# A change to a kernel

A Trainium2 kernel in raw Bass. Each change is traced through the code before it is run; then its result is given, and at the end why.

## The inputs

From the reference program:

~~~python
kernel_name = 'mk_xattn_seq_d4_seqx_r8_eb9bf3'
~~~

The reference program's inputs, by name, type and shape:

~~~text
x: float32 [8, 100, 256]
ctx_1024: float32 [8, 1444, 128]
pos_1xS: int32 [1, 100]
mask_BxS2_bk0: bool [8, 1444]
mask_BxS_ik0: int32 [8, 100]
L0_xattn_ln_q_g: float32 [256]
L0_xattn_ln_q_b: float32 [256]
L0_xattn_Wq: float32 [256, 1024]
L0_xattn_Wkv: float32 [128, 2048]
L0_xattn_Wo: float32 [1024, 256]
L0_xattn_attn_gate: float32 [1]
L0_xattn_ln_ff_g: float32 [256]
L0_xattn_ln_ff_b: float32 [256]
L0_xattn_W1: float32 [256, 1024]
L0_xattn_W2: float32 [1024, 256]
L0_xattn_ff_gate: float32 [1]
L1_xattn_ln_in_w: float32 [256]
L1_xattn_ln_post_attn_w: float32 [256]
L1_xattn_ln_post_cross_w: float32 [256]
L1_xattn_v_qkv: float32 [256, 768]
L1_xattn_l_qkv: float32 [256, 768]
L1_xattn_v_dense: float32 [256, 256]
L1_xattn_l_dense: float32 [256, 256]
L1_xattn_cq_w: float32 [256, 128]
L1_xattn_ckv_w: float32 [128, 256]
L1_xattn_cdense_w: float32 [128, 256]
L1_xattn_v_gate: float32 [256, 688]
L1_xattn_v_up: float32 [256, 688]
L1_xattn_v_down: float32 [688, 256]
L1_xattn_l_gate: float32 [256, 688]
L1_xattn_l_up: float32 [256, 688]
L1_xattn_l_down: float32 [688, 256]
L2_xattn_W_mem: float32 [256, 128]
L2_xattn_W_gate: float32 [256, 512]
L2_xattn_b_gate: float32 [256]
L2_xattn_norm_w: float32 [256]
L3_xattn_W_mem: float32 [256, 128]
L3_xattn_W_gate: float32 [256, 512]
L3_xattn_b_gate: float32 [256]
L3_xattn_norm_w: float32 [256]
~~~

## The kernel

This version passes the check below. Parts that the changes do not touch are left out, as marked.

~~~python
import numpy as np
import concourse.bass as bass
from concourse import mybir
from contextlib import ExitStack
FP32 = mybir.dt.float32
FP32R = mybir.dt.float32r
U8 = mybir.dt.uint8
I32 = mybir.dt.int32
ALU = mybir.AluOpType
ACT = mybir.ActivationFunctionType
AX = mybir.AxisListType
P = 128
B, S, D = 8, 100, 256
T = B * S
HALF = T // 2
C = D // P
SK, DM = 1444, 128
HEADS = 16
DH0 = 64
F0 = 1024
HD1, CHD1 = 16, 8
FF1 = 688
FC1 = -(-FF1 // P)
BIG = 3.0e38
FMAX = 3.4e38
CHUNKS = 12
FULL = 10
TAIL = (SK - FULL * P) // 2
assert FULL * P + 2 * TAIL == SK
def chunk_rows(c):
    return P if c < FULL else TAIL
def chunk_start(c):
    return c * P if c < FULL else FULL * P + (c - FULL) * TAIL
PIECES = [(0, 512), (512, 1024), (1024, SK)]
WIDE = dict(groups=[[128] * 4, [128] * 3, [128] * 3, [128, 128, 64]],
            q_pieces=[(0, 3), (3, 6), (6, 8), (8, 11), (11, 14), (14, 16)],
            tiles=[[c] for c in range(CHUNKS)], ring=3,
            score_slots=8, exp_lag=1, rden_slot=1, rb_slot=8, c_slot=3, t_slot=3, n_slot=3, bias_slot=6)
NARROW = dict(groups=[[S]], q_pieces=[(0, 1)],
              tiles=[[0, 1, 2, 3], [4, 5, 6, 7], [8, 9], [10, 11]], ring=2,
              s_slots=(0, 0, 1), exp_lag=2, q_slot=3, rden_slot=0, rb_slot=3, c_slot=1, n_slot=2, t_slot=3)
ATTS = [dict(WIDE, kind=0, c_pieces=2), dict(WIDE, kind=1, c_pieces=1),
        dict(NARROW, kind=2, c_pieces=1), dict(NARROW, kind=3, c_pieces=1)]
def head_at(n):
    return 2 * n if n < HEADS // 2 else 2 * n - HEADS + 1
LEAD = 1024
def batch_counts(a):
    nu = sum(len(g) for g in a["groups"])
    ng, nt, nq = len(a["groups"]), len(a["tiles"]), len(a["q_pieces"])
    return dict(raw_t=16, raw_n=32, raw_m=16 if a["kind"] == 0 else 0, q_in=0 if a["kind"] == 1 else 16,
                t_hi=1, n_hi=1, t_lo=1, n_lo=1, bias=1 if a["kind"] == 0 else 0,
                qbd=1 if a["kind"] == 1 else 0, q_mm=nq, q_hi=nq, q_lo=nq,
                s_mm=3 * nu, s_neg=3 * nu, nmax=nu, p_exp=nu, rden=3 * ng, diag=ng,
                t_mm=ng * nt, pt_hi=ng * nt, pt_lo=ng * nt, pv_mm=ng * nt,
                rb_mm=ng, rb_sb=ng, o_ev=ng if ng > 1 else 2, c_mm=a["c_pieces"], c_ev=a["c_pieces"])
COUNTS = [batch_counts(a) for a in ATTS]
STARTED_BY = dict(sync=["raw_t", "raw_n", "raw_m", "q_in"],
                  vector=["t_hi", "n_hi", "bias", "q_lo", "s_neg", "nmax", "rden", "pt_lo", "o_ev"],
                  gpsimd=["t_lo", "n_lo", "qbd", "diag"],
                  scalar=["q_hi", "p_exp", "pt_hi", "rb_sb", "c_ev"],
                  tensor=["q_mm", "s_mm", "t_mm", "pv_mm", "rb_mm", "c_mm"])
def build_layers(nc, ins, out):
    ctx = ExitStack()
    with ctx:
        def sb(name, shape, dt=FP32):
            return ctx.enter_context(nc.sbuf_tensor(name, shape, dt))
        def sem(name):
            return ctx.enter_context(nc.semaphore(name))
        x = sb("x", [P, C, T])
        big = sb("big", [P, 8 * T])
        wide = sb("wide", [P, 7, SK])
        work = sb("work", [P, 8384])
        qhi = sb("qhi", [P, 2, 1664], FP32R)
        qlo = sb("qlo", [P, 2, 1664], FP32R)
        thi = sb("thi", [P, 2, SK], FP32R)
        tlo = sb("tlo", [P, 2, SK], FP32R)
        nhi = sb("nhi", [P, 2, CHUNKS, DM], FP32R)
        nlo = sb("nlo", [P, 2, CHUNKS, DM], FP32R)
        pt = sb("pt", [P, 3, 2, 512], FP32R)
        watt = sb("watt", [P, 2304])
        vec = sb("vec", [P, 23])
        ident = sb("ident", [P, P])
        ones_r = sb("ones_r", [P, P], FP32R)
        diag_hi = sb("diag_hi", [P, 4, P], FP32R)
        diag_lo = sb("diag_lo", [P, 4, P], FP32R)
        hmask8 = sb("hmask8", [P, 8])
        hmask16 = sb("hmask16", [P, HEADS])
        eps5 = sb("eps5", [P, 1])
        eps6 = sb("eps6", [P, 1])
        vm = sb("vm", [P, T])
        cossin = sb("cossin", [P, 2, S])
        late = sb("late", [P, SK // 4 + 7])
        tgate = sb("tgate", [P, 2])
        negmin3 = sb("negmin3", [P, 7, 3])
        negmax = sb("negmax", [P, 7])
        rdn_hi = sb("rdn_hi", [P, 7], FP32R)
        ps = ctx.enter_context(nc.psum_tensor("ps", [P, 8, 512], FP32))
        pthi, ptlo = pt[:, :, 0, :], pt[:, :, 1, :]
        ones = ones_r[:, :].bitcast(FP32)
        mask_u8 = late[:, 0:SK // 4].bitcast(U8)
        warm = late[:, SK // 4:SK // 4 + 1]
        rot = late[:, 0:P]
        causal = late[0:S, P:P + S]
        rstat = late[0:S, P + S:P + S + 6 * HEADS].rearrange("p (j n) -> p j n", j=2)
        raw = work[:, 0:1536]
        outT = work[:, 1536:3136]
        bias = work[:, 3136:6024].rearrange("p (j k) -> p j k", j=2)
        rbc = work[:, 6024:6536]
        den, rdn, rdn_lo = (work[:, 8136 + 7 * n:8143 + 7 * n] for n in range(3))
        qb = work[:, 6536:8136].rearrange("p (j k) -> p j k", j=2)
        raw_narrow = wide[:, 5:7, :].rearrange("p u k -> p (u k)")[:, 0:1536]
        xe = work[:, 1536:4736].rearrange("p (e c t) -> p e c t", e=2, c=C)
        xn = work[:, 4736:6336].rearrange("p (c t) -> p c t", c=C)
        xc = work[:, 1536:3136].rearrange("p (c t) -> p c t", c=C)
        rstd = work[:, 7136:7936]
        rmask = work[:, 6336:7136].rearrange("p (e t) -> p e t", e=2)
        vtok = work[0:S, 6336:8384].rearrange("p (b d) -> p b d", b=B)
        wflat = wide[:, :, :].rearrange("p u k -> p (u k)")
        wq = wflat[:, 0:2048].rearrange("p (c n) -> p c n", c=C)
        wo = wflat[:, 0:2048].rearrange("p (c n) -> p c n", c=8)
        w1 = wflat[:, 2048:4096].rearrange("p (c n) -> p c n", c=C)
        w2 = wflat[:, 4096:6144].rearrange("p (c n) -> p c n", c=8)
        wqkv = wflat[:, 6144:9216].rearrange("p (e c n) -> p e c n", e=2, c=C)
        wcq = wflat[:, 9216:9472].rearrange("p (c n) -> p c n", c=C)
        wdn1 = wflat[:, 0:1024].rearrange("p (e c n) -> p e c n", e=2, c=C)
        kbd = wflat[:, 1024:4224].rearrange("p (j h q) -> p j h q", j=2, h=HEADS)
        sself = wflat[0:S, 4224:7424].rearrange("p (j h q) -> p j h q", j=2, h=HEADS)
        wgu = wflat[:, 0:5504].rearrange("p (g e c n) -> p g e c n", g=2, e=2, c=C)
        wdown = wflat[:, 5504:8576].rearrange("p (e c n) -> p e c n", e=2, c=FC1)
        gsilu = wflat[:, 8576:9376].rearrange("p (j t) -> p j t", j=2)
        hgu = wflat[:, 9376:9776]
        wcd = wflat[:, 9776:10032]
        wk0 = watt[:, 0:1024].rearrange("p (c n) -> p c n", c=8)
        wv0 = watt[:, 1024:2048]
        wck = watt[:, 2048:2176]
        wcv = watt[:, 2176:2304]
        wcvh = watt[:, 0:2048].rearrange("p (h n) -> p h n", h=HEADS)
        wmem = [watt[:, o:o + 256].rearrange("p (c n) -> p c n", c=C) for o in (0, 1536)]
        wmemT = [watt[:, o:o + 256] for o in (256, 1792)]
        wgate = watt[:, 512:1536].rearrange("p (c n) -> p c n", c=4)
        big8 = big[:, :].rearrange("p (c t) -> p c t", c=8)
        qk = big[:, 0:4 * T].rearrange("p (c t) -> p c t", c=4)
        qsb = big[:, 4 * T:4 * T + 4 * S].rearrange("p (j c t) -> p j c t", j=2, c=C)
        ptself = big[0:S, 5 * T:7 * T].rearrange("p (h q) -> p h q", h=HEADS)
        ctok = big[0:S, 7 * T + 512:7 * T + 768]
        cq = big[:, 0:T]
        cT = big[:, T:2 * T]
        qbd1 = big[:, 4 * T:6 * T]
        hexp = big[:, 0:12 * HALF].rearrange("p (e c t) -> p e c t", e=2, c=FC1)
        mc = big[:, 0:2 * T].rearrange("p (c t) -> p c t", c=C)
        gate = big[:, 2 * T:4 * T].rearrange("p (c t) -> p c t", c=C)
        ctxT = xn
        rotated = work[:, 4736:5536].rearrange("p (j t) -> p j t", j=2)
        postab = wflat[0:S, 4096:4096 + 2 * P]
        pos_i = wflat[:, 4352:4452].bitcast(I32)
        pos_f = wflat[:, 4452:4552]
        pos_neg = wflat[:, 4552:4652]
        onehot = wflat[0:S, 4652:4752]
        tt_i = big[:, 0:T].bitcast(I32)
        tt_one = big[:, T:2 * T].rearrange("p (b s) -> p b s", b=B)
        VEC = {n: k for k, n in enumerate(
            ["ln_q_g", "ln_q_b", "ln_ff_g", "ln_ff_b", "ln_in", "ln_cross", "ln_post", "n2", "n3", "b2", "b3"])}
        def raw_ctx(l):
            return raw if len(ATTS[l]["groups"]) > 1 else raw_narrow
        def vcol(name, c):
            return vec[:, 2 * VEC[name] + c:2 * VEC[name] + c + 1]
        A = {n: sem(n) for names in STARTED_BY.values() for n in names}
        passed = {n: sem(f"passed_{n}") for n in ("loads", "scores")}
        load_consts = sem("load_consts")
        load_x = [sem("load_x_first"), sem("load_x_second")]
        load_w0 = sem("load_w0")
        load_wo = sem("load_wo")
        load_w12 = sem("load_w12")
        load_qkv = sem("load_qkv")
        load_w1att = sem("load_w1att")
        load_d1 = sem("load_d1")
        load_rot = sem("load_rot")
        load_cd = sem("load_cd")
        load_gu = sem("load_gu")
        load_down = sem("load_down")
        load_mem = sem("load_mem")
        load_gate = sem("load_gate")
        consts = sem("consts")
        mean_mm = sem("mean_mm")
        centred = sem("centred")
        squared = sem("squared")
        var_mm = sem("var_mm")
        std_ok = sem("std_ok")
        norm_step = sem("norm_step")
        norm_ok = sem("norm_ok")
        gates_ok = sem("gates_ok")
        DENSE = ["q0", "o0", "f1", "f2", "qk", "rt", "vt", "d1", "cq", "cd", "gu", "dn", "g2", "g3"]
        mm = {n: sem(f"{n}_mm") for n in DENSE}
        ev = {n: sem(f"{n}_ev") for n in DENSE}
        rt_s = sem("rt_s")
        xe_v = sem("xe_v")
        xe_l = sem("xe_l")
        gu_h = sem("gu_h")
        gu_silu = sem("gu_silu")
        pos_ok = sem("pos_ok")
        cossin_mm = sem("cossin_mm")
        cossin_ok = sem("cossin_ok")
        bias_zero = sem("bias_zero")
        gu_v = sem("gu_v")
        vm_step = sem("vm_step")
        wcv_step = sem("wcv_step")
        fuse = sem("fuse")
        rope = sem("rope")
        sa_kbd = sem("sa_kbd")
        sa_s = sem("sa_s")
        sa_m = sem("sa_m")
        sa_x = sem("sa_x")
        sa_sub = sem("sa_sub")
        sa_e = sem("sa_e")
        sa_den = sem("sa_den")
        sa_t = sem("sa_t")
        sa_pt = sem("sa_pt")
        sa_c = sem("sa_c")
        sa_ct = sem("sa_ct")
        sa_ctt = sem("sa_ctt")
        sa_out = sem("sa_out")
        wcv_ok = sem("wcv_ok")
        stored = sem("stored")
        base = [{n: LEAD + B * sum(COUNTS[m][n] for m in range(l)) for n in A} for l in range(5)]
        def at(l, name, i, j, k=0):
            n = COUNTS[l][name]
            return i * (2 * n) + (base[l][name] + j * n + k)
        def done(l, name):
            return base[l + 1][name]
        def wait(eng, l, name, i, j, k=0):
            eng.wait_ge(A[name], at(l, name, i, j, k))
        def carry_wait(eng, name):
            eng.sem_inc(passed[name], 1)
        def next_batch(i, j):
            return i, j + 1
        def q_batch(a, i, j):
            return (i, j + 1) if len(a["groups"]) > 1 else (i, j + 2)
        def plan(a, k, nxt, after_next=False):
            groups = a["groups"]
            if len(groups) == 1:
                return ([(a["s_slots"][j], ("s", 0, 0, j)) for j in range(3)] if nxt else []) + \
                    ([(a["q_slot"], ("q", 0))] if after_next else [])
            last = k == len(groups) - 1
            ng = 0 if last else k + 1
            items = [("s", ng, u, j) for u in range(len(groups[ng])) for j in range(3)] if nxt or not last else []
            q_items = [("q", x) for x in range(len(a["q_pieces"]))] if nxt else []
            if k == len(groups) - 2:
                items += q_items
            n = len(items)
            return [(m * a["score_slots"] // n, it) for m, it in enumerate(items)]
        def unit_index(a, g, u):
            return sum(len(x) for x in a["groups"][:g]) + u
        def unit_col(a, g, u):
            return sum(sum(x) for x in a["groups"][:g]) + sum(a["groups"][g][:u])
        def slot_of(a, g, u, j):
            odd = (g if len(a["groups"]) > 1 else j) % 2
            return 4 * odd + u
        def q_cols(a, x):
            h0, h1 = a["q_pieces"][x]
            return h0 * S, h1 * S
        def q_need(a, col):
            return next(x + 1 for x in range(len(a["q_pieces"])) if q_cols(a, x)[1] >= min(col, q_cols(a, len(a["q_pieces"]) - 1)[1]))
        def s_cols(a):
            return P if a["kind"] < 2 else S
        block = ctx.enter_context(nc.Block())
        @block.sync
        def _(sp):
            for n in STARTED_BY["sync"]:
                sp.sem_inc(A[n], LEAD)
            for t in range(2):
                sp.dma_start(x[:, :, t * HALF:(t + 1) * HALF], ins["xT"][:, :, t * HALF:(t + 1) * HALF])\
                  .then_inc(load_x[t], 16)
            for dst, src in [(vec[:, :], ins["vec"]), (ident[:, :], ins["ident"]),
                             (hmask8[:, :], ins["hmask8"]), (hmask16[:, :], ins["hmask16"]),
                             (tgate[:, :], ins["gates"].partition_broadcast(P)),
                             (postab, ins["postab"]), (pos_i, ins["pos"].partition_broadcast(P)),
                             (tt_i, ins["tt"].partition_broadcast(P))]:
                sp.dma_start(dst, src).then_inc(load_consts, 16)
            sp.dma_start(wq, ins["wq"]).then_inc(load_w0, 16)
            sp.dma_start(wk0, ins["wk0"]).then_inc(load_w0, 16)
            sp.dma_start(wv0, ins["wv0"]).then_inc(load_w0, 16)
            def attention_loads(l, ready=None, first=False):
                narrow = len(ATTS[l]["groups"]) == 1
                def load_ctxT(i, j):
                    wait(sp, l, "t_lo" if narrow else "n_lo", i, j - 1, 1)
                    carry_wait(sp, "loads")
                    sp.dma_start(raw[:, 0:SK], ins["ctxT"][bass.ds(sp.snap(i * 2 + j), 1), :, :]
                                 .rearrange("o p k -> p (o k)")).then_inc(A["raw_t"], 16)
                def load_queries(i, j):
                    b = sp.snap(i * 2 + j)
                    ready(i, j)
                    if narrow:
                        wait(sp, l, "q_mm", i, j, 0)
                    else:
                        wait(sp, l, "q_mm", i, j - 1, 0)
                    carry_wait(sp, "loads")
                    if l == 0:
                        sp.dma_start(qb[:, j % 2, :].rearrange("p (c t) -> p c t", c=8),
                                     big8[:, :, bass.ds(b * S, S)]).then_inc(A["q_in"], 16)
                    else:
                        sp.dma_start(qb[:, j % 2, 0:2 * S].rearrange("p (c t) -> p c t", c=C),
                                     x[:, :, bass.ds(b * S, S)]).then_inc(A["q_in"], 16)
                def load_mask(i, j):
                    wait(sp, l, "bias", i, j - 1, 1)
                    carry_wait(sp, "loads")
                    sp.dma_start(mask_u8, ins["mask"][bass.ds(sp.snap(i * 2 + j), 1), :].rearrange("o k -> (o k)")
                                 .partition_broadcast(P)).then_inc(A["raw_m"], 16)
                def load_ctx(i, j):
                    if narrow:
                        wait(sp, l, "n_lo", i, j - 1, 1)
                    else:
                        wait(sp, l, "t_lo", i, j, 1)
                    carry_wait(sp, "loads")
                    ctx_b = ins["ctx"][bass.ds(sp.snap(i * 2 + j), 1), :, :]
                    rawn = raw_ctx(l).rearrange("p (c d) -> p c d", c=CHUNKS)
                    sp.dma_start(rawn[:, 0:FULL, :], ctx_b[:, 0:FULL * P, :]
                                 .rearrange("o (c p) d -> p (o c) d", p=P)).then_inc(A["raw_n"], 16)
                    sp.dma_start(rawn[0:TAIL, FULL:CHUNKS, :], ctx_b[:, FULL * P:SK, :]
                                 .rearrange("o (c p) d -> p (o c) d", p=TAIL)).then_inc(A["raw_n"], 16)
                if first:
                    load_ctxT(0, 0)
                elif narrow:
                    load_queries(0, 0)
                    with sp.Fori(0, B // 2 - 1) as i:
                        for j in range(2):
                            load_ctxT(i, j + 1)
                            load_queries(i, j + 1)
                            load_ctx(i, j)
                    load_ctxT(B // 2 - 1, 1)
                    load_queries(B // 2 - 1, 1)
                    for j in range(2):
                        load_ctx(B // 2 - 1, j)
                else:
                    def rest_of(i, j):
                        if l == 0:
                            load_mask(i, j)
                        load_ctx(i, j)
                    def start_of(i, j):
                        load_ctxT(i, j)
                        if l == 0:
                            load_queries(i, j)
                    start_of(0, 0)
                    with sp.Fori(0, B // 2 - 1) as i:
                        for j in range(2):
                            rest_of(i, j)
                            start_of(i, j + 1)
                    rest_of(B // 2 - 1, 0)
                    start_of(B // 2 - 1, 1)
                    rest_of(B // 2 - 1, 1)
            sp.wait_ge(consts, 2)
            attention_loads(0, lambda i, j: sp.wait_ge(ev["q0"], 8 if isinstance(i, int) and (i, j) == (0, 0) else 16))
            sp.wait_ge(A["t_mm"], done(0, "t_mm") - CHUNKS)
            sp.dma_start(wo, ins["wo"]).then_inc(load_wo, 16)
            sp.dma_start(w1, ins["w1"]).then_inc(load_w12, 16)
            sp.wait_ge(A["t_mm"], done(0, "t_mm"))
            sp.dma_start(w2, ins["w2"]).then_inc(load_w12, 16)
            for e in range(2):
                sp.dma_start(wqkv[:, e, :, :], ins["qkv"][e]).then_inc(load_qkv, 16)
            sp.dma_start(wcq, ins["wcq"]).then_inc(load_qkv, 16)
            sp.wait_ge(A["bias"], done(0, "bias"))
            sp.dma_start(rot, ins["rot"]).then_inc(load_rot, 16)
            sp.dma_start(causal, ins["causal"]).then_inc(load_rot, 16)
            sp.wait_ge(A["c_mm"], done(0, "c_mm"))
            sp.dma_start(wck, ins["wck"]).then_inc(load_w1att, 16)
            sp.dma_start(wcv, ins["wcv"]).then_inc(load_w1att, 16)
            sp.wait_ge(mm["o0"], 4)
            for e in range(2):
                sp.dma_start(wdn1[:, e, :, :], ins["dense1"][e]).then_inc(load_d1, 16)
            attention_loads(1)
            sp.wait_ge(A["n_lo"], done(1, "n_lo"))
            attention_loads(2, first=True)
            sp.wait_ge(A["t_mm"], done(1, "t_mm") - CHUNKS)
            for g in range(2):
                for e in range(2):
                    sp.dma_start(wgu[:, g, e, :, :], ins["gu"][g, e]).then_inc(load_gu, 16)
            sp.wait_ge(A["t_mm"], done(1, "t_mm"))
            sp.dma_start(wcd, ins["wcd"]).then_inc(load_cd, 16)
            for e in range(2):
                sp.dma_start(wdown[:, e, 0:FC1 - 1, :], ins["down"][e, 0:(FC1 - 1) * P, :]
                             .rearrange("(c p) n -> p c n", p=P)).then_inc(load_down, 16)
                sp.dma_start(wdown[0:FF1 % P, e, FC1 - 1, :], ins["down"][e, (FC1 - 1) * P:FF1, :])\
                  .then_inc(load_down, 16)
            sp.wait_ge(A["c_mm"], done(1, "c_mm"))
            for l in (2, 3):
                sp.dma_start(wmem[l - 2], ins["wmem"][l - 2]).then_inc(load_mem, 16)
                sp.dma_start(wmemT[l - 2], ins["wmemT"][l - 2]).then_inc(load_mem, 16)
            for l in (2, 3):
                if l == 3:
                    sp.wait_ge(mm["g2"], 4)
                sp.dma_start(wgate, ins["wgate"][l - 2]).then_inc(load_gate, 16)
                def ready(i, j):
                    of_first = isinstance(i, int) and (i, j) == (0, 0)
                    if l == 2:
                        sp.wait_ge(ev["dn"], 2 if of_first else 4)
                    else:
                        sp.wait_ge(norm_ok, 14 if of_first else 16)
                attention_loads(l, ready)
                if l == 2:
                    attention_loads(3, first=True)
            for t in range(2):
                sp.wait_ge(norm_ok, 16 + 2 * t + 2)
                sp.dma_start(out[:, :, t * HALF:(t + 1) * HALF], x[:, :, t * HALF:(t + 1) * HALF]).then_inc(stored, 16)
            sp.wait_ge(stored, 32)
        @block.tensor
        def _(pe):
            for n in STARTED_BY["tensor"]:
                pe.sem_inc(A[n], LEAD)
            pe.sem_inc(sa_ctt, LEAD)
            pe.sem_inc(sa_s, LEAD)
            pe.sem_inc(sa_c, LEAD)
            def bank(t, m):
                return ps[:, 4 * t + m % 4, 0:HALF]
            def half(ap, t):
                return ap[:, t * HALF:(t + 1) * HALF]
            def mean(n, t):
                if n == 0:
                    pe.wait_ge(load_x[t], 16)
                    pe.wait_ge(consts, 1)
                else:
                    pe.wait_ge(ev["o0"], 2 * t + 2)
                for c in range(C):
                    last = pe.matmul(bank(t, 0), ones, half(x[:, c, :], t), start=c == 0, stop=c == C - 1)
                last.then_inc(mean_mm, 1)
            def var(n, t):
                pe.wait_ge(squared, 2 * n + t + 1)
                for c in range(C):
                    last = pe.matmul(bank(t, 1), ones, half(xn[:, c, :], t), start=c == 0, stop=c == C - 1)
                last.then_inc(var_mm, 1)
            def dense(name, tiles, operands, ready, between=None):
                for t in range(2):
                    ready(t)
                    for m in range(tiles):
                        if m >= 4:
                            pe.wait_ge(ev[name], t * tiles + m - 3)
                        if t == 1 and between:
                            between(m)
                        ops = operands(t, m)
                        rows = ops[0][0].shape[1]
                        for n, (w, v) in enumerate(ops):
                            last = pe.matmul(bank(t, m)[0:rows, :], w, v, start=n == 0, stop=n == len(ops) - 1)
                        last.then_inc(mm[name], 1)
            def gate_chunk(l, t, m):
                pe.wait_ge(load_gate, 16 * (l - 1))
                for n in range(4):
                    last = pe.matmul(bank(t, m), wgate[:, n, m * P:(m + 1) * P],
                                     half((x if n < 2 else mc)[:, n % 2, :], t), start=n == 0, stop=n == 3)
                last.then_inc(mm[f"g{l}"], 1)
            def attention(l):
                a = ATTS[l]
                groups, tiles, ring = a["groups"], a["tiles"], a["ring"]
# ... lines 451 to 478 left out
                def s_piece(i, j, g, u, jj):
# ... lines 480 to 495 left out
                    dst = ps[0:m, jj, 0:k1 - k0]
                    for r, (w, v) in enumerate([(qhi, thi), (qhi, tlo), (qlo, thi)]):
                        last = pe.matmul(dst, w[:, p, col:col + m], v[:, p, k0:k1], start=r == 0, stop=r == 2)
                    last.then_inc(A["s_mm"], 1)
                def t_tile(i, j, k, c):
# ... lines 501 to 506 left out
                    for ch in tiles[c]:
                        kr, ks = chunk_rows(ch), chunk_start(ch)
                        for u, rows in enumerate(groups[k]):
                            src = wide[0:rows, slot_of(a, k, u, j), ks:ks + kr]
                            last = pe.transpose(dst[0:kr, off:off + rows], src, ident[0:rows, 0:rows])
                            off += rows
                    last.then_inc(A["t_mm"], 1)
                def pv_tile(i, j, k, c):
# ... lines 515 to 520 left out
                    w = sum(groups[k])
                    for n, ch in enumerate(tiles[c]):
                        kr = chunk_rows(ch)
                        if ngr == 1:
                            cols = slice(n * w, (n + 1) * w)
                            products = [(2 * w, nhi, pt[0:kr, tt % ring, :, cols]), (w, nlo, pthi[0:kr, tt % ring, cols])]
                            for r, (cw, lh, rh) in enumerate(products if ch == 0 else products[::-1]):
                                last = pe.matmul(ps[:, 6, 0:cw], lh[0:kr, p, ch, :], rh,
                                                 start=ch == 0 and r == 0, stop=ch == CHUNKS - 1 and r == 1)
                            continue
                        for r, (lh, rh) in enumerate([(nhi, pthi), (nhi, ptlo), (nlo, pthi)]):
                            last = pe.matmul(ps[:, 6, 0:w], lh[0:kr, p, ch, :],
                                             rh[0:kr, tt % ring, n * w:(n + 1) * w],
                                             start=ch == 0 and r == 0, stop=ch == CHUNKS - 1 and r == 2)
                    last.then_inc(A["pv_mm"], 1)
                def rb(i, j, k):
# ... lines 537 to 541 left out
                    off = 0
                    for u, rows in enumerate(groups[k]):
                        for r, d in enumerate((diag_hi, diag_lo)):
                            last = pe.matmul(ps[:, 7, off:off + rows], ones_r[0:rows, :], d[0:rows, u, 0:rows],
                                             start=r == 0, stop=r == 1)
                        off += rows
                    last.then_inc(A["rb_mm"], 1)
                def c_piece(i, j, xq):
# ... lines 550 to 568 left out
                    last.then_inc(A["c_mm"], 1)
                def item(i, j, it):
                    if it[0] == "q":
                        q_piece(i, j, it[1])
                    else:
                        s_piece(i, j, *it[1:])
                def step(i, j, k, nxt, before=None, after_next=False):
                    last = k == ngr - 1
                    items = plan(a, k, nxt, after_next)
                    for s in range(nt + 2):
                        if s < nt:
                            t_tile(i, j, k, s)
                        for at_slot, it in items:
                            if at_slot == s:
                                item(*(q_batch(a, i, j) if it[0] == "q" else next_batch(i, j) if last else (i, j)), it)
                        if s >= 2:
                            pv_tile(i, j, k, s - 2)
# ... lines 586 to 625 left out
            def ready(t):
                pe.wait_ge(norm_ok, 2 * t + 2)
                if t == 0:
                    pe.wait_ge(load_w0, 48)
            dense("q0", 8, lambda t, m: [(wq[:, c, m * P:(m + 1) * P], half(xn[:, c, :], t)) for c in range(C)], ready)
            pe.wait_ge(ev["q0"], 16)
            pe.wait_ge(pos_ok, 5)
# ... lines 633 to 636 left out
            def ready(t):
                pe.wait_ge(A["c_ev"], done(0, "c_ev"))
                pe.wait_ge(load_wo, 16)
            dense("o0", 2, lambda t, m: [(wo[:, c, m * P:(m + 1) * P], half(big8[:, c, :], t)) for c in range(8)], ready,
                  lambda m: mean(1, 0) if m == 0 else var(1, 0))
            mean(1, 1)
            var(1, 1)
            def ready(t):
                pe.wait_ge(norm_ok, 4 + 2 * t + 2)
                pe.wait_ge(load_w12, 32)
            dense("f1", 8, lambda t, m: [(w1[:, c, m * P:(m + 1) * P], half(xn[:, c, :], t)) for c in range(C)], ready)
            def ready(t):
                pe.wait_ge(ev["f1"], 8 * t + 8)
            dense("f2", 2, lambda t, m: [(w2[:, c, m * P:(m + 1) * P], half(big8[:, c, :], t)) for c in range(8)], ready,
                  lambda m: var(2, 0) if m == 1 else None)
            var(2, 1)
            def experts(w, t, m, n=P):
                return [(w[:, e, c, m * P:m * P + n], half(xe[:, e, c, :], t)) for e in range(2) for c in range(C)]
            def ready(t):
                pe.wait_ge(xe_l, t + 1)
                pe.wait_ge(load_qkv, 48)
            dense("qk", 4, lambda t, m: experts(wqkv, t, m), ready)
            def ready(t):
                pe.wait_ge(ev["qk"], 4 * t + 4)
                pe.wait_ge(load_rot, 32)
            dense("rt", 4, lambda t, m: [(rot, half(qk[:, m, :], t))], ready)
            for b in range(B):
                pe.wait_ge(rt_s, b + 1)
# ... lines 665 to 669 left out
            def sa_scores(i, j):
                pe.wait_ge(sa_kbd, i * 2 + (LEAD + j + 1))
                for n in range(4):
                    pe.wait_ge(sa_m, i * 8 + (LEAD + 4 * (j - 1) + n + 1))
                    last = pe.matmul(ps[0:S, n, 0:4 * S], qsb[:, j % 2, n // 2, :], kbd[:, j % 2, 4 * n:4 * n + 4, :],
                                     start=True, stop=True)
                    last.then_inc(sa_s, 1)
            def sa_transposes(i, j):
                pe.wait_ge(sa_e, i * 2 + (LEAD + j + 1))
                for n in range(4):
                    pe.wait_ge(sa_pt, i * 8 + (LEAD + 4 * j + n - 1))
                    for h in range(4):
                        last = pe.transpose(ps[0:S, 4 + n % 2, h * S:(h + 1) * S], sself[:, j % 2, 4 * n + h, :],
                                            ident[0:S, 0:S])
                    last.then_inc(sa_t, 1)
            def sa_values(i, j):
                pe.wait_ge(sa_pt, i * 8 + (LEAD + 4 * j + 4))
                pe.wait_ge(sa_ct, i * 2 + (LEAD + j))
                for h in range(HEADS):
                    last = pe.matmul(ps[0:S, 6, h * HD1:(h + 1) * HD1], ptself[:, h, :],
                                     vtok[:, bass.ds(i * 2 + j, 1), h * HD1:(h + 1) * HD1].rearrange("p o d -> p (o d)"),
                                     start=True, stop=True)
                last.then_inc(sa_c, 1)
            def sa_turn(i, j):
                pe.wait_ge(sa_ct, i * 2 + (LEAD + j + 1))
                pe.wait_ge(sa_out, i * 2 + (LEAD + j))
                for c in range(C):
                    last = pe.transpose(ps[:, 7, c * S:(c + 1) * S], ctok[:, c * P:(c + 1) * P], ident[0:S, 0:S])
                last.then_inc(sa_ctt, 1)
# ... lines 699 to 712 left out
            for t in range(2):
# ... lines 714 to 719 left out
                for m in range(C):
                    if t == 1 and m == 1:
                        var(3, 0)
                    ops = experts(wdn1, t, m)
                    for n, (w, v) in enumerate(ops):
                        last = pe.matmul(bank(t, m), w, v, start=n == 0, stop=n == len(ops) - 1)
                    last.then_inc(mm["d1"], 1)
            var(3, 1)
            def ready(t):
                pe.wait_ge(norm_ok, 8 + 2 * t + 2)
            dense("cq", 1, lambda t, m: [(wcq[:, c, :], half(xn[:, c, :], t)) for c in range(C)], ready)
            pe.wait_ge(ev["cq"], 2)
            pe.wait_ge(wcv_ok, 1)
            pe.wait_ge(load_w1att, 32)
            attention(1)
            def ready(t):
                pe.wait_ge(A["c_ev"], done(1, "c_ev"))
                pe.wait_ge(load_cd, 16)
            dense("cd", 2, lambda t, m: [(wcd[:, m * P:(m + 1) * P], half(cT, t))], ready,
                  lambda m: var(4, 0) if m == 1 else None)
            var(4, 1)
            for t in range(2):
# ... lines 742 to 780 left out
        def _(act):
# ... lines 782 to 786 left out
            def bank(t, m):
                return ps[:, 4 * t + m % 4, 0:HALF]
            def tok(ap, t):
                return ap[:, :, t * HALF:(t + 1) * HALF]
# ... lines 791 to 804 left out
            def table(func):
                act.activation(warm[:, 0:1], eps5[:, 0:1], func)
            def x_ready(n, t):
                if n == 2:
                    act.wait_ge(ev["f2"], 2 * t + 2)
                elif n == 3:
                    act.wait_ge(ev["d1"], 2 * t + 2)
                elif n == 4:
                    act.wait_ge(ev["cd"], 2 * t + 2)
                else:
                    act.wait_ge(fuse, 4 * (n - 5) + 2 * t + 2)
            def attention(l):
# ... lines 817 to 820 left out
                def q_hi(i, j, xq):
                    wait(act, l, "q_mm", i, j, xq + 1)
                    c0, c1 = q_cols(a, xq)
                    act.activation(qhi[:, j % 2, c0:c1], ps[:, xq % 3, 0:c1 - c0], ACT.Copy, scale=scale)\
                       .then_inc(A["q_hi"], 1)
                def p_exp(i, j, g, u):
                    s = slot_of(a, g, u, j)
                    m = s_cols(a)
                    wait(act, l, "nmax", i, j, unit_index(a, g, u) + 1)
                    act.activation(wide[0:m, s, :], wide[0:m, s, :], ACT.Exp, bias=negmax[0:m, s:s + 1], scale=-1.0,
                                   accum_out=den[0:m, s:s + 1]).then_inc(A["p_exp"], 1)
                def pt_hi(i, j, k, c):
                    tt = k * nt + c
                    kr = chunk_rows(tiles[c][0])
                    w = sum(groups[k]) * len(tiles[c])
                    wait(act, l, "pv_mm", i, j, tt - ring + 1)
                    wait(act, l, "t_mm", i, j, tt + 1)
                    act.activation(pthi[0:kr, tt % ring, 0:w], ps[0:kr, 3 + tt % ring, 0:w], ACT.Copy)\
                       .then_inc(A["pt_hi"], 1)
                def rb_out(i, j, k):
                    w = sum(groups[k])
                    wait(act, l, "o_ev", i, j, k)
                    wait(act, l, "rb_mm", i, j, k + 1)
                    act.activation(rbc[:, 0:w], ps[:, 7, 0:w], ACT.Copy).then_inc(A["rb_sb"], 1)
                def c_out(i, j, xq):
                    b = i * 2 + j
                    wait(act, l, "c_mm", i, j, xq + 1)
                    if l == 0:
                        dst, w = big8[:, 4 * xq:4 * xq + 4, bass.ds(b * S, S)], 4
                    elif l == 1:
                        dst, w = cT[:, bass.ds(b * S, S)].unsqueeze(1), 1
                    else:
                        dst, w = mc[:, :, bass.ds(b * S, S)], 2
                    act.activation(dst, ps[:, 7, 0:w * S].rearrange("p (c t) -> p c t", c=w), ACT.Copy)\
                       .then_inc(A["c_ev"], 1)
                def step(i, j, k, nxt, before=None, after_next=False):
                    last = k == ngr - 1
                    items = plan(a, k, nxt, after_next)
                    bi = next_batch(i, j) if last else (i, j)
                    for s in range(nt + 2):
                        if s < nt:
                            pt_hi(i, j, k, s)
                        for at_slot, it in items:
                            if at_slot == s and it[0] == "q":
                                q_hi(*q_batch(a, i, j), it[1])
                        for at_slot, it in items:
                            if at_slot == s - a["exp_lag"] and it[0] == "s" and it[3] == 2:
                                p_exp(*bi, it[1], it[2])
                        if before is not None and s - a["c_slot"] in range(a["c_pieces"]):
                            c_out(*before, s - a["c_slot"])
# ... lines 871 to 926 left out
            def sa_exp(i, j):
                act.wait_ge(sa_sub, i * 2 + (LEAD + j + 1))
                act.activation(sself[:, j % 2, :, :], sself[:, j % 2, :, :], ACT.Exp).then_inc(sa_e, 1)
            def sa_copies(i, j):
                for n in range(4):
                    act.wait_ge(sa_t, i * 8 + (4 * j + n + 1))
                    if n == 0:
                        act.wait_ge(sa_c, i * 2 + (LEAD + j))
                    act.activation(ptself[:, 4 * n:4 * n + 4, :], ps[0:S, 4 + n % 2, 0:4 * S]
                                   .rearrange("p (h q) -> p h q", h=4), ACT.Copy).then_inc(sa_pt, 1)
            def sa_result(i, j):
                act.wait_ge(sa_ctt, i * 2 + (LEAD + j + 1))
                act.activation(ctxT[:, :, bass.ds((i * 2 + j) * S, S)],
                               ps[:, 7, 0:2 * S].rearrange("p (c t) -> p c t", c=C), ACT.Copy).then_inc(sa_out, 1)
# ... lines 941 to 976 left out
        def _(dve):
# ... lines 978 to 982 left out
            def chain(ins):
                steps[0] += 1
                ins.then_inc(norm_step, 1)
                dve.wait_ge(norm_step, steps[0])
            def bank(t, m):
                return ps[:, 4 * t + m % 4, 0:HALF]
            def tok(ap, t):
                return ap[:, :, t * HALF:(t + 1) * HALF]
            def both(ap):
                return ap.unsqueeze(1).to_broadcast([P, C, HALF])
            def half(ap, c, t):
                return ap[:, c, t * HALF:(t + 1) * HALF]
            def centre(n, t):
                dve.wait_ge(mean_mm, 2 * n + t + 1)
                dve.scalar_tensor_tensor(tok(xc, t), both(bank(t, 0)), -1.0 / D, tok(x, t), ALU.mult, ALU.add)\
                   .then_inc(centred, 1)
            def norm(n, t, g, bvec=None, src=x, dst=xn, experts=False, between=None):
# ... lines 1000 to 1004 left out
                if experts:
                    rv, rl = rmask[:, 0, :], rmask[:, 1, :]
                    chain(dve.tensor_tensor(rv, r, vm[:, t * HALF:(t + 1) * HALF], ALU.mult))
                    chain(dve.tensor_tensor(rl, r, rv, ALU.subtract))
                    for e, re in enumerate((rv, rl)):
                        for c in range(C):
                            last = dve.scalar_tensor_tensor(xe[:, e, c, t * HALF:(t + 1) * HALF], half(src, c, t),
# ... lines 1012 to 1021 left out
            def residual(name, t, m, gcol=None):
                dve.wait_ge(mm[name], 2 * t + m + 1)
                xs = x[:, m, t * HALF:(t + 1) * HALF]
                if gcol is None:
                    dve.tensor_tensor(xs, bank(t, m), xs, ALU.add).then_inc(ev[name], 1)
                else:
                    dve.scalar_tensor_tensor(xs, bank(t, m), tgate[:, gcol:gcol + 1], xs, ALU.mult, ALU.add)\
                       .then_inc(ev[name], 1)
            def residual_norm(name, n, *norm_args, gcol=None, short=False, **norm_kwargs):
# ... lines 1031 to 1039 left out
                else:
                    norm(n, 0, *norm_args, **norm_kwargs, between=lambda: residual(name, 1, 1, gcol))
                if centred_too:
                    centre(n, 1)
                norm(n, 1, *norm_args, **norm_kwargs)
            def attention(l, first=False):
# ... lines 1046 to 1050 left out
                def t_hi(i, j):
                    wait(dve, l, "s_mm", i, j - 1, 0)
                    wait(dve, l, "raw_t", i, j, 16)
                    dve.tensor_copy(thi[:, j % 2, :], raw[:, 0:SK]).then_inc(A["t_hi"], 1)
                def n_hi(i, j):
                    wait(dve, l, "pv_mm", i, j - 1, 0)
                    wait(dve, l, "raw_n", i, j, 32)
                    dve.tensor_copy(nhi[:, j % 2, :, :], raw_ctx(l).rearrange("p (c d) -> p c d", c=CHUNKS)).then_inc(A["n_hi"], 1)
                def t_lo(i, j):
                    wait(dve, l, "t_hi", i, j, 1)
                    dve.tensor_tensor(tlo[:, j % 2, :], raw[:, 0:SK], thi[:, j % 2, :].bitcast(FP32), ALU.subtract)\
                       .then_inc(A["t_lo"], 1)
                def make_bias(i, j):
                    if l == 0:
                        wait(dve, l, "raw_m", i, j, 16)
                        dve.tensor_scalar(bias[:, j % 2, :], mask_u8, BIG, -BIG, ALU.mult, ALU.add)\
                           .then_inc(A["bias"], 1)
                def q_lo(i, j, xq):
                    c0, c1 = q_cols(a, xq)
                    wait(dve, l, "q_hi", i, j, xq + 1)
                    dve.scalar_tensor_tensor(qlo[:, j % 2, c0:c1], ps[:, xq % 3, 0:c1 - c0], scale,
                                             qhi[:, j % 2, c0:c1].bitcast(FP32), ALU.mult, ALU.subtract)\
                       .then_inc(A["q_lo"], 1)
# ... lines 1074 to 1090 left out
                def nmax(i, j, g, u):
                    s = slot_of(a, g, u, j)
                    m = s_cols(a)
                    wait(dve, l, "s_neg", i, j, 3 * unit_index(a, g, u) + 3)
                    dve.tensor_reduce(negmax[0:m, s:s + 1], negmin3[0:m, s, :], AX.X, ALU.min).then_inc(A["nmax"], 1)
# ... lines 1096 to 1110 left out
                def pt_lo(i, j, k, c):
                    tt = k * nt + c
                    kr = chunk_rows(tiles[c][0])
                    w = sum(groups[k]) * len(tiles[c])
                    wait(dve, l, "pt_hi", i, j, tt + 1)
                    dve.tensor_tensor(ptlo[0:kr, tt % ring, 0:w], ps[0:kr, 3 + tt % ring, 0:w],
                                      pthi[0:kr, tt % ring, 0:w].bitcast(FP32), ALU.subtract).then_inc(A["pt_lo"], 1)
# ... lines 1118 to 1135 left out
                def step(i, j, k, nxt, after_next=False):
                    last = k == ngr - 1
                    items = plan(a, k, nxt, after_next)
                    bi = next_batch(i, j) if last else (i, j)
                    nb = next_batch(i, j)
                    for s in range(nt + 2):
                        if s < nt and ngr == 1:
                            pt_lo(i, j, k, s)
                        for at_slot, it in items:
                            if at_slot == s:
                                if it[0] == "q":
                                    q_lo(*q_batch(a, i, j), it[1])
                                else:
                                    s_neg(*bi, *it[1:])
                                    if it[3] == 2:
                                        nmax(*bi, it[1], it[2])
                        if s < nt and ngr > 1:
                            pt_lo(i, j, k, s)
# ... lines 1154 to 1232 left out
            def sa_norm(i, j):
                ssum, srec = rstat[:, j % 2, HEADS:2 * HEADS], rstat[:, j % 2, 2 * HEADS:3 * HEADS]
                dve.wait_ge(sa_e, i * 2 + (LEAD + j + 1))
                dve.tensor_reduce(ssum, sself[:, j % 2, :, :], AX.X, ALU.add).then_inc(sa_den, 1)
                dve.wait_ge(sa_den, i * 4 + (LEAD + 2 * j + 1))
                dve.reciprocal(srec, ssum).then_inc(sa_den, 1)
                dve.wait_ge(sa_den, i * 4 + (LEAD + 2 * j + 2))
                dve.wait_ge(sa_ctt, i * 2 + (LEAD + j))
                dve.wait_ge(sa_c, i * 2 + (LEAD + j + 1))
                dve.tensor_tensor(ctok.rearrange("p (h d) -> p h d", h=HEADS),
                                  ps[0:S, 6, 0:D].rearrange("p (h d) -> p h d", h=HEADS),
                                  srec.unsqueeze(2).to_broadcast([S, HEADS, HD1]), ALU.mult).then_inc(sa_ct, 1)
# ... lines 1245 to 1318 left out
            def tok(ap, t):
                return ap[:, :, t * HALF:(t + 1) * HALF]
# ... lines 1321 to 1324 left out
                def t_lo(i, j):
                    wait(pool, l, "t_hi", i, j, 1)
                    pool.tensor_tensor(tlo[:, j % 2, :], raw[:, 0:SK], thi[:, j % 2, :].bitcast(FP32), ALU.subtract)\
                        .then_inc(A["t_lo"], 1)
                def n_lo(i, j):
                    wait(pool, l, "n_hi", i, j, 1)
                    pool.tensor_tensor(nlo[:, j % 2, :, :], raw_ctx(l).rearrange("p (c d) -> p c d", c=CHUNKS),
                                       nhi[:, j % 2, :, :].bitcast(FP32), ALU.subtract).then_inc(A["n_lo"], 1)
                def make_qbd(i, j):
                    if l == 1:
                        wait(pool, l, "q_mm", i, j, 0)
                        pool.tensor_tensor(qbd1.rearrange("p (h q) -> p h q", h=HEADS),
                                           cq[:, bass.ds((i * 2 + j) * S, S)].unsqueeze(1).to_broadcast([P, HEADS, S]),
                                           hmask16[:, :].unsqueeze(2).to_broadcast([P, HEADS, S]), ALU.mult)\
                            .then_inc(A["qbd"], 1)
                def make_diag(i, j, g):
                    s = slot_of(a, g, 0, j)
                    m = s_cols(a)
                    nu = len(groups[g])
                    wait(pool, l, "rb_mm", i, j, g)
                    wait(pool, l, "rden", i, j, 3 * g + 3)
                    eye = ident[0:m, 0:m].unsqueeze(1).to_broadcast([m, nu, m])
                    pool.tensor_tensor(diag_hi[0:m, 0:nu, 0:m], eye, rdn_hi[0:m, s:s + nu].bitcast(FP32)
                                       .unsqueeze(2).to_broadcast([m, nu, m]), ALU.mult)
                    pool.tensor_tensor(diag_lo[0:m, 0:nu, 0:m], eye, rdn_lo[0:m, s:s + nu]
                                       .unsqueeze(2).to_broadcast([m, nu, m]), ALU.mult).then_inc(A["diag"], 1)
                def step(i, j, k, nxt):
                    make_diag(i, j, k)
                    if nxt and k == 0 and ngr > 1:
                        t_lo(*next_batch(i, j))
                    if nxt and ngr == 1:
                        n_lo(*next_batch(i, j))
                    if nxt and k == 1:
                        make_qbd(*next_batch(i, j))
                    if nxt and k == 1:
                        n_lo(*next_batch(i, j))
# ... lines 1361 to 1380 left out
            def make_kbd(i, j):
                now = bass.ds((i * 2 + j) * S, S)
                pool.wait_ge(sa_s, i * 8 + (LEAD + 4 * j - 4))
                pool.tensor_copy(qsb[:, j % 2, :, :], qk[:, 0:C, now])
                for c in range(C):
                    ins_ = pool.tensor_tensor(kbd[:, j % 2, 8 * c:8 * c + 8, :],
                                              qk[:, 2 + c, now].unsqueeze(1).to_broadcast([P, 8, S]),
                                              hmask8[:, :].unsqueeze(2).to_broadcast([P, 8, S]), ALU.mult)
                ins_.then_inc(sa_kbd, 1)
# ... lines 1390 to 1426 left out
def _columns(v):
    return v.reshape(C, P).T
def _chunks(w):
    return w.reshape(-1, P, w.shape[1]).transpose(1, 0, 2)
# ... lines 1431 to 1443 left out
def kernel(**inputs):
    import concourse.bacc as bacc
    from concourse.bass_utils import run_bass_kernel_spmd
    g = {k: np.asarray(v) for k, v in inputs.items()}
    g0 = lambda k: g["L0_xattn_" + k]
    g1 = lambda k: g["L1_xattn_" + k]
    ctx = g["ctx_1024"]
    wkv, ckv = g0("Wkv"), g1("ckv_w")
# ... lines 1452 to 1472 left out
    for n, v in arrays.items():
        maps["in_" + n] = np.ascontiguousarray(v)
        aps[n] = nc.dram_tensor("in_" + n, v.shape, mybir.dt.from_np(v.dtype), kind="ExternalInput").ap()
    out = nc.dram_tensor("out_xT", (P, C, T), FP32, kind="ExternalOutput").ap()
# ... lines 1477 to 1481 left out
~~~

## The check

Each version is built for the chip and then run in the instruction-level simulator with its race detector on. The run must end, and the outputs must be finite and agree with the reference within bounds. A version can fail by a data race, a semaphore race, a deadlock, NaN or inf, wrong values, a read of memory that it has not written, or a refusal by the build. The simulator fills memory that was never written with NaN and refuses most reads of bytes that still belong to an earlier tile. The race detector takes semaphore waits and drains, with what follows from them, as order. Queue order serves between TensorE's matmuls and transposes, except in the row-tile case below; on another engine it does not order a compute instruction's write after an earlier compute instruction's read, whatever the distance. It also counts as data races, when nothing orders them, two engines on one PSUM bank and 32-partition quadrant, reads included; two matmuls from different row tiles of one tiling mode into one bank and quadrant; and two Pool instructions in which different Q7 cores both read or both write the same 16 partitions, the cores being counted from each operand's start partition. A wait on an engine's compute instruction covers its earlier compute instructions. Most reads of SBUF or PSUM bytes last written under another tensor's name are refused, padding included.

## Change 1, to the kernel above

~~~diff
--- before.py
+++ after.py
@@ -244,10 +244,11 @@
             ng = 0 if last else k + 1
             items = [("s", ng, u, j) for u in range(len(groups[ng])) for j in range(3)] if nxt or not last else []
             q_items = [("q", x) for x in range(len(a["q_pieces"]))] if nxt else []
+            n = len(items)
+            plan_ = [(m * a["score_slots"] // n, it) for m, it in enumerate(items)]
             if k == len(groups) - 2:
-                items += q_items
-            n = len(items)
-            return [(m * a["score_slots"] // n, it) for m, it in enumerate(items)]
+                plan_ += [(4 + m * 8 // len(q_items), it) for m, it in enumerate(q_items)]
+            return sorted(plan_, key=lambda z: z[0])
         def unit_index(a, g, u):
             return sum(len(x) for x in a["groups"][:g]) + u
         def unit_col(a, g, u):
~~~

### Trace

1. The diff has one hunk, in `plan`. Score items are now spread alone over `score_slots` = 8. At `k == len(groups) - 2` the query items get their own slots `4 + m * 8 // len(q_items)`, and the list is sorted by slot. This affects PSUM banks 0 to 2 (`ps[0:m, jj, ...]` for scores, `ps[:, xq % 3, ...]` for queries) and the order of work on TensorE, ScalarE and VectorE. It touches the semaphores `s_mm`, `s_neg`, `q_mm`, `q_hi` and `q_lo`. No shape, buffer or count changes.

2. Do the empty cases build? With `n` = 0 or no `q_items`, both comprehensions run over nothing, so no division takes place. The sort key is only the slot and the sort is stable, so tuples are never compared. The narrow layers return earlier. This closes.

3. Which steps change? For k = 0 and k = 1 there are 9 score items, at slots 0,0,1,2,3,4,5,6,7 as before. For k = 3 with `nxt` there are 12 items, also as before. Only k = 2 with `nxt` changes its mix, beginning with batch 0 of attention 0. At k = 2 without `nxt` there were 9 items and there still are.

4. Order at k = 2 before the change, 15 items at `m*8//15`: s0..s8 at 0,0,1,1,2,2,3,3,4, then q0..q5 at 4,5,5,6,6,7. Every score piece of group 3 came ahead of every query piece.

5. Order after: s0..s8 at 0,0,1,2,3,4,5,6,7 and q0..q5 at 4,5,6,8,9,10. Sorted, the sequence is s0..s5, q0, s6, q1, s7, q2, s8, q3, q4, q5. The last slot is 10, inside `range(nt + 2)` = 0..13, so nothing is dropped. The last `p_exp` lands at slot 7 + 1 = 8, also inside.

6. Do the engines agree on the order? TensorE, ScalarE and VectorE all call `plan`. VectorE runs `q_lo` and `s_neg` in the same list order, and ScalarE runs `q_hi` at the same slot. Producer and consumer order match, so this mismatch is excluded.

7. Banks: s6, s7, s8 are unit 2 with jj = 0, 1, 2, hence banks 0, 1, 2. q0, q1, q2 use `xq % 3` = 0, 1, 2. In the passing code q0 overwrites bank 0 after s6, so TensorE must know that VectorE has finished `s_neg` of s6. The body of `q_piece` is left out. Could another wait supply that order?

8. In the passing order s6 is at slot 3 and q0 at slot 4. Between them stand s7, s8, `pv_tile(1)` and `t_tile(4)`. Bank reuse for s8 concerns s5. Ring 3 makes `t_tile(4)` need tile 1 split, and VectorE issues `pt_lo(1)` after only the slot 0 and 1 items. Those reuse needs reach no further than s5, and `pv_tile(1)` needs `pt_lo(1)`. An order from `s_neg` of s6 to q0 therefore has to come from a wait that q0 itself carries, or an equivalent one.

9. What value does it hold? There are 4+3+3+3 = 13 units, so 39 `s_neg` per batch, and s6 is number 37 of the batch. `q_piece(i, j, x)` gets only the batch and piece, never the position in the plan, so its threshold is not moved by this hunk. It must cover number 37, or a later event that implies it.

10. With the new order TensorE reaches q0 at slot 4 of step k = 2 with s0..s5 issued, so `s_neg` can reach only number 36 of the batch. s6 stands behind q0 on the same in-order queue. VectorE's `s_neg` for s6 needs the `s_mm` of s6. TensorE waits for VectorE and VectorE waits for TensorE. The cycle closes in the first batch that has a next one, on every schedule.

11. Would the reverse reuse be covered? s6 now overwrites bank 0 after q0, whose readers are `q_hi` and `q_lo`. Formerly the previous user of that bank was s3, so a score wait for three pieces back would cover s3 and not q0. That would be a possible race, but TensorE must first get past q0. The body of `s_piece` that could settle it is left out.

12. Weighing: the stop at q0 is met first and is independent of timing, while the bank race lies behind it. The exact wait line is unseen, but the printed order and banks require it in the passing version. The forecast is a hang in attention 0, batch 0, step k = 2.

Verdict before the run: it deadlocks (chance of passing: 4 in 100).

### Result

The version deadlocked.

~~~text
DeadlockException: Deadlock detected!
simulate(): machine quiescent with 7 timeline(s) still parked — deadlock:
  Core 0: DVE waits for ACT, ACT waits for PE, PE waits for DVE.
  The program has branches, so an instruction said to be still to come may never run.
  Core 0: DVE is stuck at I-12090 (TensorScalarPtr, kernel.py:1072): q_hi (Sem117) is 1030 and must be >= 1031. ACT I-8923 (Activation, kernel.py:825) would add 1, but ACT is stuck at it; 53 more instructions would add to it.
  Core 0: ACT is stuck at I-8923 (Activation, kernel.py:825): q_mm (Sem122) is 1030 and must be >= 1031. PE I-1110 (Matmult, kernel.py:471) would add 1, but comes 3 instructions after I-16570, where PE is stuck; 53 more instructions would add to it.
  Core 0: PE is stuck at I-16570 (FusedRegOps, just before kernel.py:471): s_neg (Sem108) is 1060 and must be >= 1061. DVE I-16735 (ISA, kernel.py:1088) adds 1 on each pass of its loop, and DVE is stuck in that loop at I-12090; 323 more instructions would add to it.
  Core 0: SP is stuck at I-94 (EventSemaphore, just before kernel.py:317): t_lo (Sem113) is 1026 and must be >= 1027. PL I-16024 (TensorTensor, kernel.py:1328) adds 1 on each pass of its loop, and PL is stuck in that loop at I-16047; 14 more instructions would add to it.
  Core 0: PL is stuck at I-16047 (RegisterAlu, just before kernel.py:1348): rb_mm (Sem126) is 1026 and must be >= 1027. PE I-980 (Matmult, kernel.py:546) adds 1 on each pass of its loop, and PE is stuck in that loop at I-16570; 42 more instructions would add to it.
~~~

## Trying a fix

Step 10 found it: PE parks before `q_mm` needing `s_neg` 1061, which is `LEAD` 1024 plus step 9's number 37, at 1060. DVE waits for `q_hi` 1031, ACT for `q_mm` 1031. Query slots must therefore begin after the last score slot, 7.

~~~diff
--- before.py
+++ after.py
@@ -248,5 +248,5 @@
             plan_ = [(m * a["score_slots"] // n, it) for m, it in enumerate(items)]
             if k == len(groups) - 2:
-                plan_ += [(4 + m * 8 // len(q_items), it) for m, it in enumerate(q_items)]
+                plan_ += [(a["score_slots"] + m * 4 // len(q_items), it) for m, it in enumerate(q_items)]
             return sorted(plan_, key=lambda z: z[0])
         def unit_index(a, g, u):
~~~

Scores keep slots 0 to 7 and queries get 8, 8, 9, 10, 10, 11, below `nt + 2` = 14, so the passing relative order returns. `pv_tile` for tile 11 likely waits for `pt_lo`, issued after the last `q_lo`, before step k = 3 reuses the banks. The risk is an unseen wait around `rb_slot` = 8, where queries now meet the reciprocal broadcast; the printed order shows no cycle. Chance of passing: 90 in 100.

The patched version passed the check.

The run confirms that the order, which the three engines already shared before the patch, now ends; it was not run on a chip. The patch cures the cycle and keeps separate slots for both kinds, but gives up the interleaving of queries with s6 to s8. "must therefore begin after the last score slot, 7" is too strong: q0 has to follow only s6, at slot 5. The wait of `pv_tile` in the forecast guesses at left-out lines.

## Why change 1 failed

The deciding rule comes from the code's waits: a count that a piece waits for must not need, directly or through another engine, work that stands behind the wait on the same in-order queue. Here q0 on TensorE waited for the `s_neg` of s6, and that needs the matmuls of s6, which stood behind q0. Before the change, `plan` put all nine score pieces ahead of q0 and so protected the wait.

A chip would hang too (not run): matmuls, and the instructions of ScalarE and VectorE, start in program order, and the Trainium skill's page on debugging hangs lists unsatisfiable semaphore waits as a cause.

The trace in hindsight. Step 10 decided it, with the counts of steps 4, 5 and 9, which the recount confirms.

Steps 7 to 10 inferred the wait of `q_piece`, whose lines are left out, from the printed order and banks; the message then printed its value. It also adds ACT as the middle link, with DVE parked at `q_lo`.

The possible race of step 11 was never reached (not run). The patched version does not have that order: all nine score pieces precede q0, as they did before the change.

To carry over. When a change reorders work whose waits hold counts fixed by piece number, list the new issue order of each engine and check that nothing which such a count needs, directly or through another engine, stands behind the wait on its in-order queue. The thresholds do not move with the plan.
